# A change to a kernel

A Trainium2 kernel in raw Bass. Each change is traced through the code before it is run; then its result is given, and at the end why.

## The inputs

From the reference program:

~~~python
kernel_name = 'mk_seq_preln_d2_jaxref_r4_515e0a'
~~~

The reference program's inputs, by name, type and shape:

~~~text
L0_attn_x: float32 [4, 1024, 256]
L0_attn_W_in: float32 [256, 1024]
L0_attn_W_A: float32 [512, 16]
L0_attn_W_B: float32 [512, 16]
L0_attn_W_C: float32 [512, 16]
L0_attn_W_out: float32 [512, 256]
L0_attn_norm_w: float32 [512]
L0_ffn_gate_w: float32 [8, 256]
L0_ffn_gate_b: float32 [8]
L0_ffn_w1: float32 [8, 256, 512]
L0_ffn_b1: float32 [8, 512]
L0_ffn_w2: float32 [8, 512, 256]
L0_ffn_b2: float32 [8, 256]
L1_attn_W_qkv: float32 [768, 256]
L1_attn_W_o: float32 [256, 256]
L1_ffn_Wr: float32 [256, 16]
L1_ffn_Wg: float32 [16, 256, 128]
L1_ffn_Wu: float32 [16, 256, 128]
L1_ffn_Wd: float32 [16, 128, 256]
L1_ffn_Sg: float32 [256, 256]
L1_ffn_Su: float32 [256, 256]
L1_ffn_Sd: float32 [256, 256]
~~~

## The kernel

This version passes the check below. Parts that the changes do not touch are left out, as marked.

~~~python
import concourse.bass as bass
from concourse import mybir
from contextlib import ExitStack
FP32 = mybir.dt.float32
FP32R = mybir.dt.float32r
BF16 = mybir.dt.bfloat16
U32 = mybir.dt.uint32
ALU = mybir.AluOpType
ACT = mybir.ActivationFunctionType
AXX = mybir.AxisListType.X
P = 128
H = P // 2
BATCH, SEQ, DM = 4, 1024, 256
TOK = BATCH * SEQ
NT = TOK // P
TPB = SEQ // P
KD = DM // P
LN_EPS = 1e-5
DI, NS = 512, 16
KI = DI // P
NH, HD = 16, 16
RMS_EPS = 1.1920929e-07
class Chain:
    def __init__(self, eng, sem, per_tile):
        self.eng, self.sem, self.per, self.k, self.base = eng, sem, per_tile, 0, 0
    def at(self, t):
        assert self.k in (0, self.per), (self.k, self.per)
        self.base, self.k = t * self.per, 0
    def step(self, ins):
        ins.then_inc(self.sem, 1)
        self.k += 1
        return ins
    def wait(self):
        self.eng.wait_ge(self.sem, self.base + self.k)
    def link(self, ins):
        self.step(ins)
        self.wait()
def wait_apart(eng, const_ready, *waits):
    values = [(s, v if isinstance(v, int) else eng.compute_val(v)) for s, v in waits if not isinstance(v, int) or v > 0]
    eng.wait_ge(const_ready, 6)
    for s, v in values:
        eng.wait_ge(s, v)
def wait(eng, sem, value):
    if not isinstance(value, int) or value > 0:
        eng.wait_ge(sem, value)
def nothing(t, k, s):
    pass
def pipeline(eng, tiles, stages, unroll=2, order=None):
    interleaved(eng, tiles, [(s, stages[s]) for s in (order or range(len(stages)))], unroll)
def interleaved(eng, tiles, steps, unroll=2):
    lags = max(lag for lag, _ in steps)
    first = -(-(lags + 2) // unroll) * unroll
    def at(tau):
        for lag, step in steps:
            if 0 <= tau - lag < tiles:
                step(tau - lag, (tau - lag) // unroll, (tau - lag) % unroll)
    for tau in range(first):
        at(tau)
    with eng.Fori(first // unroll, tiles // unroll) as turn:
        for r in range(unroll):
            for lag, step in steps:
                d = r - lag
# ... lines 63 to 81 stand in the diff
    with nc.Block() as block:
        @block.gpsimd
        def _(pool):
            fills = ((ident, 0.0), (neg_tri, -1.0), (neg_suf, -1.0), (neg_one, -1.0), (one, 1.0),
                     (ones_row, 1.0), (mhalf, -0.5), (causal4, 1.0), (neg_mid1, 0.0))
            for tile, value in fills:
                nc.gpsimd.memset(tile[:], value).then_inc(made, 1)
            pool.wait_ge(made, len(fills))
            nc.gpsimd.affine_select(out=ident[:], in_=ident[:], compare_op=ALU.not_equal, fill=1.0, base=0,
                                    pattern=[[-1, P]], channel_multiplier=1).then_inc(ready, 1)
            nc.gpsimd.affine_select(out=neg_tri[:], in_=neg_tri[:], compare_op=ALU.is_ge, fill=0.0, base=0,
                                    pattern=[[1, P]], channel_multiplier=-1).then_inc(ready, 1)
            nc.gpsimd.affine_select(out=neg_suf[:], in_=neg_suf[:], compare_op=ALU.is_gt, fill=0.0, base=0,
                                    pattern=[[-1, P]], channel_multiplier=1).then_inc(ready, 1)
            nc.gpsimd.affine_select(out=causal4[:], in_=causal4[:], compare_op=ALU.is_ge, fill=0.0, base=0,
                                    pattern=[[0, 4], [1, P]], channel_multiplier=-1).then_inc(ready, 1)
            pool.wait_ge(ready, 4)
            nc.gpsimd.tensor_copy(neg_mid0[:], neg_tri[:]).then_inc(made, 1)
            nc.gpsimd.tensor_copy(neg_mid1[:, H:P], neg_tri[:, H:P]).then_inc(made, 1)
            pool.wait_ge(made, len(fills) + 2)
            nc.gpsimd.tensor_scalar(neg_mid0[0:32, :], neg_tri[0:32, :], 1.0, None, ALU.add).then_inc(made, 1)
            for p0, p1 in ((0, 32), (32, 64), (64, 96)):
                nc.gpsimd.tensor_scalar(neg_mid1[p0:p1, H:P], neg_tri[p0:p1, H:P], 1.0, None, ALU.add).then_inc(made, 1)
            pool.wait_ge(made, len(fills) + 6)
            nc.gpsimd.tensor_copy(neg_own[:, 0:H], neg_mid0[:, 0:H]).then_inc(ready, 1)
            nc.gpsimd.tensor_copy(neg_own[:, H:P], neg_mid1[:, H:P]).then_inc(ready, 1)
            pool.wait_ge(ready, 6)
    return c
CAP = TOK + P
G = 2
NG = NT // G
def front(nc, sb, pb, sem, c, x_in, w_in_dram, w_abc_dram, w_out_dram, norm_w_dram, x1_dram, w_gate_dram, gate_b_dram,
          gathered, kept, E, fetch):
    ident, mhalf, one, neg_one, causal4 = c["ident"], c["mhalf"], c["one"], c["neg_one"], c["causal4"]
# ... lines 116 to 121 left out
    best_all, pos_f_all, moved = kept["best_at"], kept["pos_f"], kept["moved"]
    w_in = sb("w_in", [P, KD, 2 * DI])
    w_abc = sb("w_abc", [P, KI, 3 * NS])
    w_out = sb("w_out", [P, KI, DM])
    norm_w = sb("norm_w", [P, KI])
    w_gate = sb("w_gate", [P, KD, E])
    gate_b = sb("gate_b", [P, E])
# ... lines 129 to 177 left out
    row = sb("row", [P, B4, E])
# ... lines 179 to 202 left out
    ps_s = pb("ps_s", [P, B4, P])
# ... lines 204 to 209 left out
    w_in_loaded, w_abc_loaded, w_out_loaded, w_gate_loaded, w_steps, zeroed, set_up = (sem("p_" + n) for n in (
# ... lines 211 to 238 left out
    def live(ch):
        return 0 <= ch < C
    with nc.Block() as block:
# ... lines 242 to 276 left out
        def _(pool):
# ... lines 278 to 312 left out
            nc.gpsimd.affine_select(out=earlier[:], in_=earlier[:], compare_op=ALU.is_gt, fill=0.0, base=0,
                                    pattern=[[1, P]], channel_multiplier=-1).then_inc(set_up, 1)
# ... lines 315 to 346 left out
        def _(dve):
# ... lines 348 to 404 left out
            def add(q, b):
# ... lines 406 to 456 left out
            def weights(r):
# ... lines 458 to 571 left out
        def _(act):
# ... lines 573 to 605 left out
            def exp_sums(q):
# ... lines 607 to 609 left out
                nc.scalar.activation(e_inv[:].rearrange("p b n -> p (b n)"), ps_cum[:, 0:S4], ACT.Exp,
                                     scale=-1.0).then_inc(exps_ready, 1)
# ... lines 612 to 937 left out
def run_experts(nc, sb, pb, sem, c, name, E, gathered, outputs, kept, up, down, weights, late):
    ident = c["ident"]
    n_list = 2 * NT + E - 1
    width, w_up, b_up = up
# ... lines 942 to 966 left out
    def live(t):
        return 0 <= t < n_list
# ... lines 969 to 1080 left out
def project_qkv(nc, sb, pb, sem, c, x_dram, outputs, kept, sum_dram, w_qkv_dram, rope_dram, qkt_dram, v_dram):
# ... lines 1082 to 1085 left out
    QK = 2 * DM
    NB = 4
    HI = HD // 2
    w = sb("w_qkv", [P, KD, 3 * DM])
    w_qk = sb("d_w_qk", [P, KD, NB, P])
    rope = sb("d_rope", [P, TPB, 2 * HD])
# ... lines 1092 to 1112 left out
     rstd_ready, xn_ready, xnt_done, xnt_ready, qk_done, v_done, v_ready, by_ready, sum_ready, hi_ready, lo_ready) = (
# ... lines 1114 to 1118 left out
    gathered = c["moved"]["d_gathered"]
# ... lines 1120 to 1124 left out
    def live(g):
        return 0 <= g < groups
    with nc.Block() as block:
        @block.sync
        def _(sp):
# ... lines 1130 to 1138 left out
            def store_qk(g):
                s = g % 2
                for n in range(NB):
                    which, odd = n // 2, n % 2
                    def turned(part):
                        first = part * QK + which * DM
# ... lines 1145 to 1167 left out
        def _(pool):
# ... lines 1169 to 1178 left out
            def add_turned(g, which):
# ... lines 1180 to 1184 left out
                nc.gpsimd.tensor_tensor(qk[:, 2 * which + 1, :], by[:, s, which, 2, :], by[:, s, which, 3, :], ALU.add).then_inc(sum_ready, 1)
# ... lines 1186 to 1197 left out
        def _(dve):
            dve.wait_ge(rope_loaded, 16)
            for i, first in ((0, 0), (1, HD + 1)):
                nc.vector.tensor_copy(spread[:, i].rearrange("p c (h d) -> p c h d", d=HI),
                                      rope[:, :, first:first + HD - 1:2].unsqueeze(2).broadcast_to([P, TPB, NH, HI])).then_inc(spread_ready, 1)
            def add_experts(g):
                s = g % 2
                dve.wait_ge(x_loaded[s], 16 * (g // 2) + 16)
                dve.wait_ge(gathered[s], 32 * J * (g // 2) + 32 * J)
                wait(dve, x2_stored[s], 16 * (g // 2))
                prob = kept["prob"]
                for j in range(J):
                    nc.vector.scalar_tensor_tensor(out=part[:, j, :], in0=ye[:, s, j, 0, :], scalar=prob[:, J * g + j, 0:1],
                                                   in1=x_t[:, s, j, :], op0=ALU.mult, op1=ALU.add).then_inc(part_ready, 1)
                for j in range(J):
                    dve.wait_ge(part_ready, J * g + j + 1)
                    nc.vector.scalar_tensor_tensor(out=x2[:, s, j, :], in0=ye[:, s, j, 1, :], scalar=prob[:, J * g + j, 1:2],
                                                   in1=part[:, j, :], op0=ALU.mult, op1=ALU.add).then_inc(x2_ready, 1)
# ... lines 1216 to 1222 left out
                nc.vector.tensor_scalar(var_eps[:], mean_var[:, :, 1], LN_EPS, None, ALU.add).then_inc(var_ready, 1)
            def normalise(g):
                dve.wait_ge(rstd_ready, g + 1)
                wait(dve, xnt_done, KD * g)
                for j in range(J):
                    nc.vector.tensor_scalar(xn[:, j, :], x2[:, g % 2, j, :], mean_var[:, j, 0:1], rstd[:, j:j + 1],
                                            ALU.subtract, ALU.mult).then_inc(xn_ready, 1)
# ... lines 1230 to 1286 left out
        def _(pe):
# ... lines 1288 to 1292 left out
            def transpose_x(g):
                wait(pe, xnt_ready, KD * g)
                for kd in range(KD):
                    for j in range(J):
                        if kd == 0:
                            pe.wait_ge(xn_ready, J * g + j + 1)
# ... lines 1299 to 1321 left out
PAIRS = NH // 2
RINGQ = 4
QW = 2 * P
SUM_ROW = HD
def attention(nc, sb, pb, sem, c, qkt_dram, v_dram, heads_dram, inv_dram, fetch):
    ident = c["ident"]
    pairs = BATCH * PAIRS
    NC = TPB
    VR = HD + 1
    KS = 4 * HD
    STC = 4 * P
    area = sum((NC - kc) * P for kc in range(NC))
    NST = area // STC
    MAX_ROW = 96
    ks = sb("t_ks", [P, 2 * RINGQ, SEQ], FP32R)
# ... lines 1337 to 1344 stand in the diff
    att = sb("t_att", [P, 2, 2 * QW])
    ps_s = [pb(f"t_ps_s{i}", [P, NC * P]) for i in range(2)]
# ... lines 1347 to 1353 stand in the diff
    order = [[(0, 0)], [(0, 1)], [(1, 1)], [(2, 1)], [(3, 1)], [(4, 1)], [(1, 0), (3, 0)], [(2, 0), (6, 1)], [(5, 1), (7, 1)]]
    chunks, place, diagonals = [], {}, []
    for n, together in enumerate(order):
        pieces, col = [], 0
        for kc, h in together:
            q0, width = region[kc, h]
            pieces.append((kc, q0, col, width))
# ... lines 1361 to 1363 left out
            col += width
        chunks.append(pieces)
    mask_at = {kc: n for n, (kc, _, _) in enumerate(diagonals)}
    lanes = []
    for g in range(4):
        full, part = [], []
        for head, quarter in ((0, 3 - g), (1, g)):
            for kc in range(2 * quarter + 2):
                q0 = max(quarter * QW, kc * P)
                width = (quarter + 1) * QW - q0
# ... lines 1374 to 1380 stand in the diff
    sums_loaded, inv_ready, inv_stored = sem("t_sums_loaded"), sem("t_inv_ready"), sem("t_inv_stored")
    zeroed, q_zeroed, filled, set_up = sem("t_zeroed"), sem("t_q_zeroed"), sem("t_filled"), sem("t_set_up")
    qk_loaded = [sem(f"t_qk_loaded{s}") for s in range(RINGQ)]
    row_loaded = [sem(f"t_row_loaded{s}") for s in range(RINGQ)]
    stored = [sem(f"t_stored{s}") for s in range(2)]
    (v_loaded, vs_ready, s_done, unit_ready, maxt_done, neg_ready, st_done, exp_ready, masked, av_done, att_ready) = (
        sem("t_" + n) for n in ("v_loaded", "vs_ready", "s_done", "unit_ready", "maxt_done", "neg_ready", "st_done",
                                "exp_ready", "masked", "av_done", "att_ready"))
    def live(p):
        return 0 <= p < pairs
    with nc.Block() as block:
        @block.sync
        def _(sp):
            def load(p):
                s, first = p % RINGQ, (p % PAIRS) * 2 * HD
                cols = bass.ts(p // PAIRS, SEQ)
                wait(sp, st_done, NX * (p - RINGQ) + NX)
                for part in range(4):
                    for dst, which, hl in ((qs, 0, part % 2), (ks, 1, part // 2)):
                        rows = hl * 2 * DM + which * DM + first
                        sp.dma_start(dst[part * HD:(part + 1) * HD, 2 * s:2 * s + 2, :].bitcast(FP32),
                                     qkt_dram[rows:rows + 2 * HD, cols].rearrange("(h d) t -> d h t", h=2)).then_inc(qk_loaded[s], 16)
            def load_v(b):
                wait(sp, vs_ready, b)
                sp.dma_start(v_raw[:], v_dram[bass.ts(b, SEQ), :].rearrange("(c p) d -> p c d", p=P)).then_inc(v_loaded, 16)
# ... lines 1406 to 1412 stand in the diff
                             neg_max[:, p % 2, :].bitcast(FP32)).then_inc(row_loaded[s], 16)
            def store(p):
                sp.wait_ge(att_ready, p + 1)
                sp.dma_start(heads_dram[p], att[:, p % 2, :]).then_inc(stored[p % 2], 16)
# ... lines 1417 to 1437 left out
                sp.wait_ge(stored[s], 16 * (pairs // 2))
            sp.wait_ge(inv_stored, 16 * (BATCH - 1))
        @block.gpsimd
        def _(pool):
# ... lines 1442 to 1453 stand in the diff
                wait(pool, av_done, NR * PAIRS * (b - 1))
                for kc in range(NC):
                    last = nc.gpsimd.tensor_copy(vs[:, b % 2, kc, :, 0:HD], v_raw[:, kc, :].rearrange("p (h d) -> p h d", d=HD))
                last.then_inc(vs_ready, 1)
            def mask(p):
                for head in range(2):
                    for kc, n, at in diagonals:
                        pool.wait_ge(exp_ready, NX * p + NST * head + n + 1)
                        diag = probs[:, p % 2, head, at:at + P]
                        nc.gpsimd.affine_select(out=diag, in_=diag, compare_op=ALU.is_ge, fill=0.0, base=0,
                                                pattern=[[1, P]], channel_multiplier=-1).then_inc(masked, 1)
# ... lines 1465 to 1469 left out
        @block.vector
        def _(dve):
            nc.vector.memset(ps_o[:], 0.0).then_inc(filled, 1)
            nc.vector.memset(row_max[:], 0.0).then_inc(filled, 1)
# ... lines 1474 to 1486 stand in the diff
        def _(act):
            def negate(p):
                act.wait_ge(maxt_done, p + 1)
                if p >= 2:
                    act.wait_ge(row_loaded[(p - 2) % RINGQ], 16 * ((p - 2) // RINGQ + 1))
                nc.scalar.activation(neg_max[:, p % 2, :], ps_max[:], ACT.Copy, scale=-1.0).then_inc(neg_ready, 1)
            def exponentials(p, i):
# ... lines 1494 to 1496 left out
                base = (i % NST) * STC
                nc.scalar.activation(probs[:, p % 2, i // NST, base:base + STC], ps_st[i % 2][:], ACT.Exp,
                                     scale=HD ** -0.5).then_inc(exp_ready, 1)
# ... lines 1500 to 1504 left out
            for tick in range(pairs + 3):
                if tick == 4:
                    fetch(act)
# ... lines 1508 to 1510 left out
                    if i == 3 and live(tick - 1):
                        negate(tick - 1)
                    if i == NX - 2 and live(tick - 3):
                        take_out(tick - 3)
# ... lines 1515 to 1521 stand in the diff
                wait(pe, unit_ready, NU * p + i - 1)
                width = (qc + 1) * P
# ... lines 1524 to 1531 stand in the diff
                wait(pe, neg_ready, p)
                nc.tensor.transpose(ps_max[:], row_max[:, p % 2, :], ident[:]).then_inc(maxt_done, 1)
            def chunk(p, i):
                at = 2 * (p % RINGQ) + i // NST
                if i == 0:
                    pe.wait_ge(row_loaded[p % RINGQ], 16 * (p // RINGQ + 1))
                wait(pe, exp_ready, NX * p + i - 1)
                for kc, q0, col, width in chunks[i % NST]:
                    last = nc.tensor.matmul(ps_st[i % 2][:, col:col + width], ks[:, at, kc * P:(kc + 1) * P], qs[:, at, q0:q0 + width],
                                            start=True, stop=True)
                last.then_inc(st_done, 1)
            def average(p, r):
# ... lines 1544 to 1546 left out
                steps = [lane[r] for lane in lanes]
                pe.wait_ge(exp_ready, NX * p + max(NST * head + place[kc, q0 // STC][0] + 1 for head, kc, q0, *_ in steps))
                masks = [NC * head + mask_at[kc] + 1 for head, kc, q0, *_ in steps if q0 == kc * P]
                if masks:
                    pe.wait_ge(masked, 2 * NC * p + max(masks))
                for g, (head, kc, q0, width, col) in enumerate(steps):
                    _, at, first = place[kc, q0 // STC]
                    at += q0 - first
                    last = nc.tensor.matmul(ps_o[32 * g:32 * g + VR, col:col + width],
                                            vs[:, (p // PAIRS) % 2, kc, 2 * (p % PAIRS) + head, :],
                                            probs[:, p % 2, head, at:at + width],
                                            start=(r == 0), stop=(r == NR - 1), skip_group_check=True)
                last.then_inc(av_done, 1)
            def keep_busy(i, width):
# ... lines 1561 to 1569 stand in the diff
                        chunk(tick - 2, i)
                    elif tick < 2 and i < NU:
                        keep_busy(i, 2 * P)
                    if i == 2 and live(tick - 1):
                        transpose_max(tick - 1)
                    if i < NU and live(tick):
# ... lines 1576 to 1584 left out
def back(nc, sb, pb, sem, c, E, heads_dram, inv_dram, res_dram, gathered, w_o_dram, w_gate_dram, total, xnt,
         kept, fetch):
    ident, mhalf = c["ident"], c["mhalf"]
    tile_list, best, soft, soft_best = kept["tiles"], kept["best"], kept["soft"], kept["soft_best"]
    best_all, pos_f_all, moved = kept["best_at"], kept["pos_f"], kept["moved"]
    n_list = 2 * NT + E - 1
    R, X = 3, 5
# ... lines 1592 to 1610 left out
    row = sb("k_row", [P, G, E])
# ... lines 1612 to 1646 left out
    def live(g):
        return 0 <= g < NG
    with nc.Block() as block:
        @block.sync
        def _(sp):
# ... lines 1652 to 1673 left out
            sp.wait_ge(set_up, 10)
            for e in range(E):
                sp.dma_start(gathered[E * CAP + e * P:E * CAP + (e + 1) * P, :], zeros[:]).then_inc(padded, 16)
            sp.wait_ge(list_ready, 1)
            for e0 in range(0, E, 4):
                rows = nc.values_load_multi_w_load_instructions(
                    pad_row[0:1, e0:e0 + 4], engines=[sp.engine], min_val=0, max_val=(E - 1) * CAP + TOK,
                    skip_runtime_bounds_check_because="a row is a region's start and a count of at most all tokens")[1]
                for at in rows:
                    sp.dma_start(gathered[bass.ds(at, P), :], zeros[:]).then_inc(padded, 16)
            sp.wait_ge(padded, 32 * E)
        @block.gpsimd
        def _(pool):
            for tile, value in ((zeros, 0.0), (one_e, 1.0), (earlier, 1.0), (all_ones, 1.0), (both, 0.0)):
                nc.gpsimd.memset(tile[:], value).then_inc(set_up, 1)
            for tile, step, n in ((experts, 1, E), (free_row, CAP, E), (region, CAP, E)):
                nc.gpsimd.iota(tile[:], pattern=[[step, n]], base=0, channel_multiplier=0,
                               allow_small_or_imprecise_dtypes=True).then_inc(set_up, 1)
            nc.gpsimd.iota(place_no[:], pattern=[[0, 1]], base=0, channel_multiplier=1,
                           allow_small_or_imprecise_dtypes=True).then_inc(set_up, 1)
            pool.wait_ge(set_up, 9)
            nc.gpsimd.affine_select(out=earlier[:], in_=earlier[:], compare_op=ALU.is_gt, fill=0.0, base=0,
# ... lines 1696 to 1701 stand in the diff
                    pool.wait_ge(pos_ready, g + 1)
                for i in range(2):
                    nc.gpsimd.indirect_dma_start(
                        out=gathered[:, :], out_offset=bass.IndirectOffsetOnAxis(ap=pos[:, g * G + j, i:i + 1], axis=0),
                        in_=xn[:, g % X, j, :], in_offset=None).then_inc(scattered[g % X], 16)
# ... lines 1707 to 1716 left out
        def _(dve):
            norm_chain = Chain(dve, ln_steps, 2 * G)
# ... lines 1719 to 1723 left out
            def scale(g):
                dve.wait_ge(x_loaded[g % R], 80 * (g // R) + 80)
                wait(dve, wo_done, g - 1)
                nc.vector.tensor_tensor(scaled[:, g % 2], headst[:, g % R], inv_t[:, g % R], ALU.mult).then_inc(scaled_ready, 1)
            def add_res(g):
                dve.wait_ge(wo_done, g + 1)
                nc.vector.tensor_tensor(total[:, g * G:(g + 1) * G], res[:, g % R], ps_wo[g % 2][:], ALU.add).then_inc(x_ready, 1)
            def measure(g):
# ... lines 1732 to 1739 left out
                nc.vector.tensor_scalar(var_eps[:, g % 2], mean_var[:, g % 2, :, 1], LN_EPS, None, ALU.add).then_inc(var_ready, 1)
            def centre(g):
                dve.wait_ge(rstd_ready, g + 1)
                wait(dve, xn_ready, G * (g - 1))
                nc.vector.scalar_tensor_tensor(out=bias[:, g % 2], in0=mean_var[:, g % 2, :, 0], scalar=-1.0, in1=rstd[:, g % 2],
                                               op0=ALU.mult, op1=ALU.mult).then_inc(bias_ready, 1)
            def choose(g):
# ... lines 1747 to 1764 left out
                nc.vector.tensor_tensor(both[:, 0:G], hot[:, :, 0, :], hot[:, :, 1, :], ALU.add).then_inc(both_ready, 1)
            def place(g):
                place_chain.at(g)
                dve.wait_ge(rank_done, g + 1)
                wait(dve, row_ready, 2 * g)
                nc.vector.tensor_tensor(row[:], free_row[:].unsqueeze(1).broadcast_to([P, G, E]),
                                        ps_rank[:, 0:G * E].rearrange("p (j e) -> p j e", e=E), ALU.add).then_inc(row_ready, 1)
                dve.wait_ge(row_ready, 2 * g + 1)
                nc.vector.tensor_tensor(free_row[:], free_row[:], ps_rank[:, G * E:(G + 1) * E], ALU.add).then_inc(row_ready, 1)
                place_chain.link(nc.vector.tensor_tensor(hot_row[:], hot[:], row[:].unsqueeze(2).broadcast_to([P, G, 2, E]), ALU.mult))
                place_chain.link(nc.vector.reduce_sum(pos_f_all[:, g * G:(g + 1) * G, :], hot_row[:], AXX))
# ... lines 1776 to 1781 stand in the diff
                    add_res(tick)
# ... lines 1783 to 1792 stand in the diff
                if live(tick - 2):
                    place(tick - 2)
            chain = Chain(dve, list_steps, 11)
            chain.at(0)
# ... lines 1797 to 1799 left out
            chain.link(nc.vector.tensor_scalar(count_i[:], count[:], float(P - 1), None, ALU.add))
            chain.link(nc.vector.tensor_scalar(count_i[:], count_i[:], P.bit_length() - 1, None, ALU.logical_shift_right))
            chain.link(nc.vector.tensor_copy(n_tiles[:], count_i[:]))
            chain.step(nc.vector.tensor_scalar(room[:], n_tiles[:], -float(P), float(CAP), ALU.mult, ALU.add))
            chain.link(nc.vector.tensor_tensor_scan(end[:], one_e[:], n_tiles[:], 0.0, ALU.mult, ALU.add))
            chain.link(nc.vector.tensor_scalar(passed[:, 0], end[:], place_no[:], None, ALU.is_le))
            chain.link(nc.vector.tensor_tensor(passed[:, 1], passed[:, 0], room[:], ALU.mult))
            chain.link(nc.vector.reduce_sum(sums_of[:], passed[:], AXX))
            nc.vector.tensor_scalar(entry[:, 0:1], sums_of[:, 0:1], float(E - 1), None, ALU.min).then_inc(entry_ready, 1)
            nc.vector.scalar_tensor_tensor(out=entry[:, 1:2], in0=place_no[:], scalar=float(P), in1=sums_of[:, 1:2], op0=ALU.mult,
                                           op1=ALU.add).then_inc(entry_ready, 1)
# ... lines 1811 to 1816 left out
        def _(act):
            def normalise(g):
# ... lines 1819 to 1821 left out
                for j in range(G):
                    nc.scalar.activation(xn[:, g % X, j, :], total[:, g * G + j, :], ACT.Identity, bias=bias[:, g % 2, j:j + 1],
                                         scale=rstd[:, g % 2, j:j + 1]).then_inc(xn_ready, 1)
# ... lines 1825 to 1837 left out
        def _(pe):
            def attend(g):
                pe.wait_ge(scaled_ready, g + 1)
                wait(pe, x_ready, g - 1)
                for j in range(G):
                    for kd in range(KD):
                        last = nc.tensor.matmul(ps_wo[g % 2][:, j, :], scaled[:, g % 2, kd, j * P:(j + 1) * P], w_o[:, kd, :],
                                                start=(kd == 0), stop=(kd == KD - 1))
                last.then_inc(wo_done, 1)
            def turn_x(g):
                wait(pe, xt_ready, g - 1)
                for j in range(G):
                    pe.wait_ge(xn_ready, G * g + j + 1)
# ... lines 1851 to 1861 left out
            def rank(g):
                pe.wait_ge(both_ready, g + 1)
                tiles = both[:].rearrange("p j e -> p (j e)")
                nc.tensor.matmul(ps_rank, earlier[:], tiles, start=True, stop=False)
                for j in range(1, G + 1):
# ... lines 1867 to 1875 stand in the diff
                    rank(tick - 2)
                if live(tick - 1):
                    if tick == 1:
                        pe.wait_ge(w_loaded, 16)
# ... lines 1880 to 1884 left out
def finish(nc, sb, pb, sem, c, outputs, kept, total, xnt, weights, out_dram):
    w_up, w_down, w_loaded = weights
    FS = w_up.shape[2] // 2
    FB = FS // P
    R = 3
# ... lines 1890 to 1899 left out
    gathered = [sem(f"f_came{s}") for s in range(R)]
    stored = [sem(f"f_stored{s}") for s in range(2)]
    def live(g):
        return 0 <= g < NG
    with nc.Block() as block:
        @block.gpsimd
        def _(pool):
            for g in range(NG):
                wait(pool, two_added, G * (g - R + 1))
                for j in range(G):
                    for i in range(2):
                        nc.gpsimd.indirect_dma_start(
                            out=ye[:, g % R, j, i, :], out_offset=None, in_=outputs[:, :],
                            in_offset=bass.IndirectOffsetOnAxis(ap=kept["pos"][:, g * G + j, i:i + 1], axis=0)).then_inc(gathered[g % R], 16)
        @block.vector
        def _(dve):
# ... lines 1916 to 1922 left out
            def combine(g):
                dve.wait_ge(gathered[g % R], 32 * G * (g // R) + 32 * G)
                for j in range(G):
                    t = g * G + j
                    nc.vector.scalar_tensor_tensor(out=total[:, t, :], in0=ye[:, g % R, j, 0, :], scalar=kept["prob"][:, t, 0:1],
                                                   in1=total[:, t, :], op0=ALU.mult, op1=ALU.add).then_inc(one_added, 1)
                for j in range(G):
                    t = g * G + j
                    dve.wait_ge(one_added, t + 1)
                    nc.vector.scalar_tensor_tensor(out=total[:, t, :], in0=ye[:, g % R, j, 1, :], scalar=kept["prob"][:, t, 1:2],
                                                   in1=total[:, t, :], op0=ALU.mult, op1=ALU.add).then_inc(two_added, 1)
# ... lines 1934 to 1936 left out
                nc.vector.tensor_tensor(y[:, g % 2], total[:, g * G:(g + 1) * G, :], ps_y[g % 2][:], ALU.add).then_inc(y_ready, 1)
# ... lines 1938 to 1984 left out
def build(nc, x, w_in, w_abc, w_out, norm_w, gate_w, gate_b, w1, b1, w2, b2, w_qkv, w_o, rope, w_route, w_gu, w_d,
          sg, su, sd, out):
    E0, E1 = gate_w.shape[1], w_route.shape[1]
    H0, F1 = w1.shape[2], w_d.shape[1]
# ... lines 1989 to 1992 left out
    def phase(build_it, *args, **more):
        with ExitStack() as own:
            def own_sem(n):
                s = own.enter_context(nc.semaphore(n))
                used.append(s.num)
                return s
            build_it(nc, lambda n, s, d=FP32: own.enter_context(nc.sbuf_tensor(n, s, d)),
                     lambda n, s, d=FP32: own.enter_context(nc.psum_tensor(n, s, d)),
                     own_sem, *args, **more)
    def router_keep(own, name, E):
        sb = lambda n, s, d=FP32: own.enter_context(nc.sbuf_tensor(name + n, s, d))
        return {"E": E, "pos": sb("pos_all", [P, NT, 2], U32), "prob": sb("prob_all", [P, NT, 2]),
                "tiles": sb("tile_list", [1, 2, 2 * NT + E - 1], U32), "best_at": sb("best_all", [P, NT, 2]),
                "pos_f": sb("pos_f_all", [P, NT, 2]), "moved": sb("moved", [P, E]), "shift": sb("shift", [P, NT, 2]),
                "experts": sb("experts", [P, E])}
    x1_dram, x2_dram, v_dram = (scratch(n, [TOK, DM]) for n in ("x1_dram", "x2_dram", "v_dram"))
    headst_dram = scratch("headst_dram", [BATCH * PAIRS, P, 2 * QW])
    inv_dram = scratch("inv_dram", [BATCH * PAIRS, 4, 2 * QW])
    qkt_dram = scratch("qkt_dram", [4 * DM, TOK])
    gathered = [scratch(f"gathered{i}_dram", [E * (CAP + P), DM]) for i, E in enumerate((E0, E1))]
    outputs = [scratch(f"outputs{i}_dram", [(2 * NT + E - 1) * P, DM]) for i, E in enumerate((E0, E1))]
# ... lines 2014 to 2034 stand in the diff
                pool.sem_clear(range(min(used), max(used) + 1))
        wsb = lambda n, s, d=FP32: whole.enter_context(nc.sbuf_tensor(n, s, d))
        wgu_sb = wsb("wgu_sb", [P, KD, E1 * 2 * F1])
        phase(attention, c, qkt_dram, v_dram, headst_dram, inv_dram, lambda eng: load_moe1_up(eng, moe1_loaded, wgu_sb, w_gu))
        wd_sb = wsb("wd_sb", [P, F1 // P, E1 * DM])
        kept = router_keep(whole, "r1_", E1)
        kept.update(best=wsb("r1_best", [P, NT, 8]), soft=wsb("r1_soft", [P, NT, E1]), soft_best=wsb("r1_soft_best", [P, NT, 2]),
                    sum=wsb("r1_soft_sum", [P, NT]), inv=wsb("r1_soft_inv", [P, NT]), here=wsb("r1_here", [P, 2 * NT, E1]),
                    steps=Chain(nc.vector, sem("r1_settled"), 8))
        total = wsb("whole_sum", [P, NT, DM])
        xnt_all = wsb("xnt_all", [P, KD, TOK])
        shared = wsb("w_shared_up", [P, KD, 2 * sg.shape[1]]), wsb("w_shared_down", [P, sg.shape[1] // P, DM]), sem("shared_loaded")
        phase(back, c, E1, headst_dram, inv_dram, x2_dram, gathered[1], w_o, w_route, total, xnt_all, kept,
              lambda eng: (load_moe1_down(eng, moe1_loaded, wd_sb, w_d), load_shared(eng, shared, sg, su, sd)))
        phase(run_experts, c, "m1_", E1, gathered[1], outputs[1], kept, (2 * F1, wgu_sb, None), (F1 // P, wd_sb, None),
              (moe1_loaded, 16 * (KD + 1)), lambda dve, i: settle(dve, nc, kept, i))
        phase(finish, c, outputs[1], kept, total, xnt_all, shared, flat(out))
def settle(dve, nc, kept, i):
    steps, E = kept["steps"], kept["E"]
    here, picks = kept["here"][:], kept["best_at"][:].rearrange("p t i -> p (t i)")
    if i == 5:
        steps.at(0)
        steps.step(nc.vector.tensor_tensor(here, kept["experts"][:].unsqueeze(1).broadcast_to([P, 2 * NT, E]),
                                           picks.unsqueeze(2).broadcast_to([P, 2 * NT, E]), ALU.is_equal))
    if i == 7:
        steps.wait()
        steps.step(nc.vector.tensor_tensor(here, here, kept["moved"][:].unsqueeze(1).broadcast_to([P, 2 * NT, E]), ALU.mult))
    if i == 9:
        steps.wait()
        steps.step(nc.vector.reduce_sum(kept["shift"][:].rearrange("p t i -> p (t i)"), here, AXX))
    if i == 11:
        steps.wait()
        steps.link(nc.vector.tensor_tensor(kept["shift"][:], kept["shift"][:], kept["pos_f"][:], ALU.add))
        steps.step(nc.vector.tensor_copy(kept["pos"][:], kept["shift"][:]))
    if i == 13 and "soft" in kept:
        steps.step(nc.vector.reduce_sum(kept["sum"][:], kept["soft"][:], AXX))
    if i == 15 and "soft" in kept:
        steps.wait()
        steps.link(nc.vector.reciprocal(kept["inv"][:], kept["sum"][:]))
        steps.step(nc.vector.tensor_tensor(kept["prob"][:], kept["soft_best"][:], kept["inv"][:].unsqueeze(2).broadcast_to([P, NT, 2]), ALU.mult))
    if i == 17:
        steps.wait()
def load_moe0(eng, loaded, w1_sb, w1, w2_sb, w2, b1_sb, b1, b2_sb, b2):
    H0 = w1.shape[2]
    for j in range(KD):
        eng.dma_start(w1_sb[:, j, :].rearrange("p (e h) -> p e h", h=H0),
                     w1[:, j * P:(j + 1) * P, :].rearrange("e p h -> p e h")).then_inc(loaded, 16)
    for j in range(H0 // P):
        eng.dma_start(w2_sb[:, j, :].rearrange("p (e h) -> p e h", h=DM),
                     w2[:, j * P:(j + 1) * P, :].rearrange("e p h -> p e h")).then_inc(loaded, 16)
    for dst, src in ((b1_sb, b1), (b2_sb, b2)):
        eng.dma_start(dst[:], src.rearrange("e h -> (e h)").partition_broadcast(P)).then_inc(loaded, 16)
    return 16 * (KD + H0 // P + 2)
def load_shared(eng, weights, sg, su, sd):
    w_up, w_down, loaded = weights
    FS = sg.shape[1]
    eng.dma_start(w_up[:, :, 0:FS], sg.rearrange("(k p) n -> p k n", p=P)).then_inc(loaded, 16)
    eng.dma_start(w_up[:, :, FS:2 * FS], su.rearrange("(k p) n -> p k n", p=P)).then_inc(loaded, 16)
    eng.dma_start(w_down[:], sd.rearrange("(k p) n -> p k n", p=P)).then_inc(loaded, 16)
# ... lines 2094 to 2097 left out
def load_moe1_down(eng, loaded, wd_sb, w_d):
    eng.dma_start(wd_sb[:, 0, :].rearrange("p (e h) -> p e h", h=DM), w_d.rearrange("e p h -> p e h")).then_inc(loaded, 16)
_OUTS = [((4, 1024, 256), 'float32')]
def kernel(**inputs):
# ... lines 2102 to 2109 left out
    rope = _np.concatenate([_np.repeat(cos, 2, axis=1), _np.stack([-sin, sin], axis=-1).reshape(SEQ, HD)], axis=1)
    laid_out = {
# ... lines 2112 to 2117 left out
        "rope": _np.tile(rope.astype(_np.float32), (BATCH, 1)),
# ... lines 2119 to 2123 left out
    for name, value in laid_out.items():
        value = _np.ascontiguousarray(value)
        arrays[f"in_{name}_dram"] = value
        args.append(nc.dram_tensor(f"in_{name}_dram", value.shape, _mybir.dt.from_np(value.dtype), kind="ExternalInput").ap())
    for i, (shape, dtype) in enumerate(_OUTS):
        args.append(nc.dram_tensor(f"out_{i}_dram", shape, _mybir.dt.from_np(_np.dtype(dtype)), kind="ExternalOutput").ap())
# ... lines 2130 to 2132 left out
~~~

## The check

Each version is built for the chip and then run in the instruction-level simulator with its race detector on. The run must end, and the outputs must be finite and agree with the reference within bounds. A version can fail by a data race, a semaphore race, a deadlock, NaN or inf, wrong values, a read of memory that it has not written, or a refusal by the build. The simulator fills memory that was never written with NaN and refuses most reads of bytes that still belong to an earlier tile.

## Change 1, to the kernel above

~~~diff
--- before.py
+++ after.py
@@ -63,19 +63,19 @@
                 step(turn * unroll + d, turn + d // unroll, d % unroll)
     for tau in range(tiles, tiles + lags):
         at(tau)
-def constants(nc, sb, sem):
+def constants(nc, sb, early, sem):
     c = {}
     c["ident"] = ident = sb("ident", [P, P])
-    c["neg_tri"] = neg_tri = sb("neg_tri", [P, P])
-    c["neg_suf"] = neg_suf = sb("neg_suf", [P, P])
-    c["neg_mid0"] = neg_mid0 = sb("neg_mid0", [P, P])
-    c["neg_mid1"] = neg_mid1 = sb("neg_mid1", [P, P])
-    c["neg_own"] = neg_own = sb("neg_own", [P, P])
-    c["neg_one"] = neg_one = sb("neg_one", [P, 1])
     c["one"] = one = sb("one", [P, 1])
     c["ones_row"] = ones_row = sb("ones_row", [1, P])
     c["mhalf"] = mhalf = sb("mhalf", [P, 4])
     c["causal4"] = causal4 = sb("causal4", [P, 4, P])
+    c["neg_tri"] = neg_tri = early("neg_tri", [P, P])
+    c["neg_suf"] = neg_suf = early("neg_suf", [P, P])
+    c["neg_mid0"] = neg_mid0 = early("neg_mid0", [P, P])
+    c["neg_mid1"] = neg_mid1 = early("neg_mid1", [P, P])
+    c["neg_own"] = neg_own = early("neg_own", [P, P])
+    c["neg_one"] = neg_one = early("neg_one", [P, 1])
     made = sem("const_filled")
     ready = sem("const_ready")
     c["ready"] = ready
@@ -1337,8 +1337,8 @@
     qs = sb("t_qs", [P, 2 * RINGQ, SEQ], FP32R)
     v_raw = sb("t_v_raw", [P, NC, DM])
     vs = sb("t_vs", [P, 2, NC, NH, VR])
-    later = sb("t_later", [P, P], BF16)
-    ident_b = sb("t_ident_b", [P, P], BF16)
+    later = sb("t_later", [P, NC * P], BF16)
+    seen = sb("t_seen", [P, 2, NC * P], BF16)
     row_max = sb("t_row_max", [P, 2, 2 * NC])
     neg_max = sb("t_neg_max", [2 * NC, 2, P], FP32R)
     probs = sb("t_probs", [P, 2, 2, area])
@@ -1347,7 +1347,7 @@
     ps_st = [pb(f"t_ps_st{i}", [P, STC]) for i in range(2)]
     ps_max = pb("t_ps_max", [2 * NC, P])
     ps_o = pb("t_ps_o", [P, 2 * QW])
-    units = [u for i in range(NC) for u in ((0, NC - 1 - i), (1, i))]
+    units = [[u for i in range(NC) for u in ((0, NC - 1 - i), (1, i))], [u for i in range(NC) for u in ((0, i), (1, NC - 1 - i))]]
     HALF = NC // 2
     region = {(kc, h): (max(kc, HALF * h) * P, (HALF * (h + 1) - max(kc, HALF * h)) * P)
               for kc in range(NC) for h in range(kc // HALF, 2)}
@@ -1374,7 +1374,7 @@
                 (full if width == QW else part).append((head, kc, q0, width, head * QW + q0 - quarter * QW))
         lanes.append(full + part)
     NR = len(lanes[0])
-    NU = len(units)
+    NU = len(units[0])
     NX = 2 * NST
     avg_at = {0: (0,), 2: (1,), 4: (2,), 6: (3,), 7: (4,), 9: (5,), 11: (6,), 13: (7,), 15: (8,), 16: (9,)}
     sums = v_raw[:, 0:BATCH - 1, 0:P]
@@ -1406,7 +1406,7 @@
             def row(p):
                 s = p % RINGQ
                 if p == 0:
-                    sp.wait_ge(filled, 6)
+                    sp.wait_ge(filled, 5)
                     sp.wait_ge(q_zeroed, 1)
                 sp.wait_ge(neg_ready, p + 1)
                 sp.dma_start(qs[MAX_ROW:MAX_ROW + 1, 2 * s:2 * s + 2, :].bitcast(FP32).rearrange("o h (c q) -> o (h c) q", c=NC),
@@ -1442,12 +1442,10 @@
             nc.gpsimd.memset(qs[KS:P].bitcast(FP32), 0.0).then_inc(q_zeroed, 1)
             pool.wait_ge(q_zeroed, 1)
             nc.gpsimd.memset(later[:], 0.0).then_inc(filled, 1)
-            nc.gpsimd.memset(ident_b[:], 0.0).then_inc(filled, 1)
             nc.gpsimd.memset(vs[:], 1.0).then_inc(filled, 1)
-            pool.wait_ge(filled, 6)
-            nc.gpsimd.affine_select(out=later[:], in_=later[:], compare_op=ALU.is_ge, fill=-1.0e30, base=0,
-                                    pattern=[[-1, P]], channel_multiplier=1).then_inc(set_up, 1)
-            nc.gpsimd.affine_select(out=ident_b[:], in_=ident_b[:], compare_op=ALU.not_equal, fill=1.0, base=0,
+            pool.wait_ge(filled, 5)
+            last_keys = later[:, (NC - 1) * P:]
+            nc.gpsimd.affine_select(out=last_keys, in_=last_keys, compare_op=ALU.is_ge, fill=-1.0e30, base=0,
                                     pattern=[[-1, P]], channel_multiplier=1).then_inc(set_up, 1)
             def values(b):
                 pool.wait_ge(v_loaded, 16 * b + 16)
@@ -1474,13 +1472,16 @@
             nc.vector.memset(ks[KS:P].bitcast(FP32), 0.0).then_inc(zeroed, 1)
             dve.wait_ge(zeroed, 1)
             nc.vector.memset(ks[MAX_ROW:MAX_ROW + 1].bitcast(FP32), 1.0).then_inc(filled, 1)
-            dve.wait_ge(filled, 6)
+            dve.wait_ge(set_up, 1)
             for p in range(pairs):
                 wait(dve, maxt_done, p - 1)
-                for i, (head, qc) in enumerate(units):
+                for i, (head, qc) in enumerate(units[p % 2]):
                     dve.wait_ge(s_done, NU * p + i + 1)
-                    nc.vector.reduce_max(row_max[:, p % 2, head * NC + qc:head * NC + qc + 1],
-                                         ps_s[i % 2][:, 0:(qc + 1) * P], AXX).then_inc(unit_ready, 1)
+                    width = (qc + 1) * P
+                    at = head * NC + qc
+                    nc.vector.tensor_tensor_reduce(out=seen[:, i % 2, 0:width], in0=ps_s[i % 2][:, 0:width],
+                                                   in1=later[:, NC * P - width:], scale=1.0, scalar=-3.0e38, op0=ALU.add,
+                                                   op1=ALU.max, accum_out=row_max[:, p % 2, at:at + 1]).then_inc(unit_ready, 1)
             dve.wait_ge(sums_loaded, 16 * (BATCH - 1))
             nc.vector.reciprocal(sums, sums).then_inc(inv_ready, 1)
         @block.scalar
@@ -1515,7 +1516,7 @@
         @block.tensor
         def _(pe):
             def unit(p, i):
-                head, qc = units[i]
+                head, qc = units[p % 2][i]
                 at = 2 * (p % RINGQ) + head
                 if i == 0:
                     pe.wait_ge(qk_loaded[p % RINGQ], 128 * (p // RINGQ + 1))
@@ -1524,8 +1525,7 @@
                 for k0 in range(0, width, STC):
                     k1 = min(k0 + STC, width)
                     last = nc.tensor.matmul(ps_s[i % 2][:, k0:k1], qs[0:MAX_ROW, at, qc * P:(qc + 1) * P], ks[0:MAX_ROW, at, k0:k1],
-                                            start=True, stop=k1 < width)
-                last = nc.tensor.matmul(ps_s[i % 2][:, qc * P:width], ident_b[:], later[:], start=False, stop=True)
+                                            start=True, stop=True)
                 last.then_inc(s_done, 1)
             def transpose_max(p):
                 pe.wait_ge(unit_ready, NU * p + NU)
@@ -1561,9 +1561,8 @@
                 nc.tensor.matmul(ps_st[i % 2][:, 0:width], ident[:], c["causal4"][:, 0:width // P, :], start=True, stop=True)
             for i in range(6):
                 keep_busy(i, 4 * P)
-            pe.wait_ge(filled, 6)
+            pe.wait_ge(filled, 5)
             pe.wait_ge(q_zeroed, 1)
-            pe.wait_ge(set_up, 2)
             for tick in range(pairs + 3):
                 for i in range(NX):
                     if live(tick - 2):
@@ -1696,6 +1695,7 @@
                                     pattern=[[1, P]], channel_multiplier=-1).then_inc(set_up, 1)
             def rsqrt(g):
                 pool.wait_ge(var_ready, g + 1)
+                wait(pool, xn_ready, G * (g - 1))
                 nc.gpsimd.tensor_tensor(rstd[:, g % 2], var_eps[:, g % 2], mhalf[:, 0:G], ALU.pow).then_inc(rstd_ready, 1)
             def scatter(g, j):
                 if j == 0:
@@ -1776,6 +1776,7 @@
                 nc.vector.tensor_copy(pos[:, g * G:(g + 1) * G, :], pos_f_all[:, g * G:(g + 1) * G, :]).then_inc(pos_ready, 1)
             scale(0)
             invert()
+            scale(1)
             dve.wait_ge(set_up, 10)
             for tick in range(NG + 2):
                 if live(tick):
@@ -1783,10 +1784,10 @@
                     measure(tick)
                 if live(tick - 2):
                     choose(tick - 2)
-                if live(tick + 1):
-                    scale(tick + 1)
                 if live(tick):
                     centre(tick)
+                if live(tick + 2):
+                    scale(tick + 2)
                 if tick == NG + 1:
                     nc.vector.tensor_tensor(soft[:], logits[:], best[:, :, 0:1].broadcast_to([P, NT, E]), ALU.subtract).then_inc(shifted_ready, 1)
                     nc.vector.tensor_tensor(soft_best[:], best[:, :, 0:2], best[:, :, 0:1].broadcast_to([P, NT, 2]), ALU.subtract).then_inc(shifted_ready, 1)
@@ -1867,9 +1868,10 @@
                     last = nc.tensor.matmul(ps_rank[:, j * E:], all_ones[:], tiles[:, 0:(G + 1 - j) * E], start=False, stop=(j == G))
                 last.then_inc(rank_done, 1)
             pe.wait_ge(w_o_loaded, 32)
+            attend(0)
             for tick in range(NG + 2):
-                if live(tick):
-                    attend(tick)
+                if live(tick + 1):
+                    attend(tick + 1)
                 if live(tick - 1):
                     turn_x(tick - 1)
                 if live(tick - 2):
@@ -2014,21 +2016,23 @@
     with ExitStack() as whole:
         keep = lambda n, s, d=FP32: whole.enter_context(nc.sbuf_tensor(n, s, d))
         sem = lambda n: whole.enter_context(nc.semaphore(n))
-        c = constants(nc, keep, sem)
         moe0_loaded, moe1_loaded = sem("moe0_loaded"), sem("moe1_loaded")
-        c["moved"] = {n: [sem(f"{n}{s}") for s in range(2)] for n in ("r0_scattered", "d_gathered", "r1_scattered", "f_gathered")}
         x_in = flat(x)
-        kept = router_keep(whole, "r0_", E0)
-        with ExitStack() as weights:
-            wsb = lambda n, s, d=FP32: weights.enter_context(nc.sbuf_tensor(n, s, d))
-            w1_sb, w2_sb = wsb("w1_sb", [P, KD, E0 * H0]), wsb("w2_sb", [P, H0 // P, E0 * DM])
-            b1_sb, b2_sb = wsb("b1_sb", [P, E0 * H0]), wsb("b2_sb", [P, E0 * DM])
-            fetch = lambda eng: load_moe0(eng, moe0_loaded, w1_sb, w1, w2_sb, w2, b1_sb, b1, b2_sb, b2)
-            phase(front, c, x_in, w_in, w_abc, w_out, norm_w, x1_dram, gate_w, gate_b, gathered[0], kept, E0, fetch)
-            kept.update(here=wsb("r0_here", [P, 2 * NT, E0]), steps=Chain(nc.vector, sem("r0_settled"), 5))
-            phase(run_experts, c, "m0_", E0, gathered[0], outputs[0], kept, (H0, w1_sb, b1_sb), (H0 // P, w2_sb, b2_sb),
-                  (moe0_loaded, 16 * (KD + H0 // P + 2)), lambda dve, i: settle(dve, nc, kept, i))
-        phase(project_qkv, c, x1_dram, outputs[0], kept, x2_dram, w_qkv, rope, qkt_dram, v_dram)
+        with ExitStack() as first:
+            early = lambda n, s, d=FP32: first.enter_context(nc.sbuf_tensor(n, s, d))
+            c = constants(nc, keep, early, sem)
+            c["moved"] = {n: [sem(f"{n}{s}") for s in range(2)] for n in ("r0_scattered", "d_gathered", "r1_scattered", "f_gathered")}
+            kept = router_keep(first, "r0_", E0)
+            with ExitStack() as weights:
+                wsb = lambda n, s, d=FP32: weights.enter_context(nc.sbuf_tensor(n, s, d))
+                w1_sb, w2_sb = wsb("w1_sb", [P, KD, E0 * H0]), wsb("w2_sb", [P, H0 // P, E0 * DM])
+                b1_sb, b2_sb = wsb("b1_sb", [P, E0 * H0]), wsb("b2_sb", [P, E0 * DM])
+                fetch = lambda eng: load_moe0(eng, moe0_loaded, w1_sb, w1, w2_sb, w2, b1_sb, b1, b2_sb, b2)
+                phase(front, c, x_in, w_in, w_abc, w_out, norm_w, x1_dram, gate_w, gate_b, gathered[0], kept, E0, fetch)
+                kept.update(here=wsb("r0_here", [P, 2 * NT, E0]), steps=Chain(nc.vector, sem("r0_settled"), 5))
+                phase(run_experts, c, "m0_", E0, gathered[0], outputs[0], kept, (H0, w1_sb, b1_sb), (H0 // P, w2_sb, b2_sb),
+                      (moe0_loaded, 16 * (KD + H0 // P + 2)), lambda dve, i: settle(dve, nc, kept, i))
+            phase(project_qkv, c, x1_dram, outputs[0], kept, x2_dram, w_qkv, rope, qkt_dram, v_dram)
         with nc.Block() as block:
             @block.gpsimd
             def _(pool):
~~~

### Trace

1. Hunks in order.
- `constants`: the six `neg_*` tiles move to the allocator `early`.
- Attention SBUF: `later` grows to [128,1024] bf16; `ident_b` goes; `seen` [128,2,1024] bf16 is new.
- `units`: two orders, chosen by `p % 2`; `NU` stays 16.
- `row`: wait on `filled` 6 to 5.
- Pool set-up: one memset and one `affine_select` go; the select acts on `later[:, 896:]`; `set_up` ends at 1.
- DVE: waits on `set_up` 1; `reduce_max` becomes `tensor_tensor_reduce` reading `ps_s`, `later`, writing `seen`, `row_max`.
- PE `unit`: new order; mask matmul removed; `stop=True`.
- PE prologue: `filled` 5; `set_up` wait removed.
- `back` Pool `rsqrt`: new wait on `xn_ready`.
- `back` DVE: `scale(1)` in the prologue; `scale(tick + 2)` after `centre`.
- `back` PE: `attend` runs one tick earlier.
- `build`: stack `first` holds the `neg_*` tiles and the `r0_` tensors, and closes after `project_qkv`.

2. Allocation. `constants` takes the `keep` tiles first and the `early` tiles after them. `kept.update(... sem("r0_settled"))` is a semaphore on `whole`, so no SBUF tensor of `whole` is allocated while `first` is open. After `first` closes, the printed attention, `back` and `finish` code uses `ident`, `causal4`, `mhalf`, all on `keep`. `kept` is rebound to `r1_` before `back`. Growth in attention per partition: `later` +1792, `seen` +4096, `ident_b` -256, total +5632 bytes. Freed: five 512-byte tiles plus 4, and `r0_` pos, prob, best, pos_f, shift at 256 each, `tile_list` 8·(63+E0), `moved` and `experts` at 4·E0 each, about 4.4 KiB. Net growth is near 1.1 KiB. E1 = 16 and F1 = 128 follow from the printed input shapes; the total is not formed here.

3. Count of `filled`. DVE: `ps_o`, `row_max`, `ks[MAX_ROW]` give 3. Pool: `later`, `vs` give 2. The total is 5, and SP, Pool and PE all wait for the full 5. `set_up` has one increment and one waiter at 1. Pool passes `wait_ge(filled, 5)` before the select, so DVE's `set_up` wait also covers the `row_max` memset and the `later` memset. PE no longer reads `later` or `ident_b`, so its `set_up` wait had nothing left to guard.

4. Mask values. Unit qc=0: width 128, `later[:, 896:1024]`, the triangle alone. qc=3: width 512, `later[:, 512:1024]`, 384 zero columns and then the triangle on the diagonal block. qc=7: the whole tile. The select keeps 0 where partition − column ≥ 0 and fills -1e30 elsewhere, as the identity matmul added before. The memset writes all 1024 columns, so no unwritten byte is read. The max starts from -3e38 and meets finite values.

5. PSUM groups. width 1024 gives k0=0 and 512, each one bank, each `start=True, stop=True`. No accumulation remains. One PSUM input (`ps_s`) and one SBUF input (`later`) respect the one-PSUM-input rule that the Trainium skill, PSUM — Partial Sum Buffer, states for VectorE. `accum_out` is the fp32 `row_max`; `seen` is a bf16 SBUF output never read. Whether the builder objects to this operand mix is not visible in the printed lines.

6. Is the write of `seen[:, i % 2]` ordered against the earlier write of the same slot? DVE unit i waits `s_done ≥ 16p+i+1`. PE unit i waited `unit_ready ≥ 16p+i-1`, the completion of DVE unit i−2, the previous writer of that slot. p=0,i=2: `unit_ready ≥ 1`, unit 0 done. p=5,i=0: ≥ 79, unit 14 of pair 4 done. p=31,i=15: ≥ 510. The same wait frees `ps_s[i % 2]`. `row_max[:, p % 2]` is guarded by `wait(dve, maxt_done, p - 1)`. Both orders list all 16 (head, qc) pairs, and PE and DVE index the same list; `transpose_max` waits `NU * p + NU`.

7. `scale(g)` early, slot `scaled[:, g % 2]`. It waits `wo_done ≥ g-1`, the end of `attend(g-2)`, the last reader. `scale(1)`: no wait, first use of slot 1. `scale(15)` at tick 13: `wo_done ≥ 14`. The increments of `scaled_ready` stay in order 0,1,2,…,15. It also waits `x_loaded[g % 3] ≥ 80*(g//3)+80`: g=2 needs slot 2 at 80, g=3 slot 0 at 160.

8. Can load g be issued by DVE tick g−2? With R=3, load g overwrites the slots of g−3: `res` is read by `add_res(g-3)` at tick g−3, `headst` and `inv_t` by `scale(g-3)` earlier. Both precede tick g−2 on DVE, so a wait on `x_ready ≥ g-2` is met. The SP load waits, lines 1652 to 1673, are left out, as is the body of `invert`.

9. `attend(g)` early, banks `ps_wo[g % 2]`. It waits `scaled_ready ≥ g+1` and `x_ready ≥ g-1`, the end of `add_res(g-2)`. attend 2 needs `scale(2)`, at the end of DVE tick 0, which needs of PE `wo_done ≥ 1` only. `add_res(1)` needs attend 1, already issued. In general `attend(t+1)` needs DVE tick t−1 up to `scale`, and that needs `choose(t-3)`, fed by `turn_x(t-3)` at PE tick t−2. `place(t-2)` at DVE tick t needs `rank(t-2)` at PE tick t, behind `attend(t+1)` and `turn_x(t-1)`, which depend on DVE tick t−1 and ACT only. Last: attend 15 at PE tick 14, `scale(15)` at DVE tick 13. Every edge points backward, so no cycle forms.

10. What order did the old schedule give that the new one loses? Before, `add_res(g)` waited on `attend(g)`, which followed `turn_x(g-2)` and its wait `xn_ready ≥ 2(g-2)+2`. So `rsqrt(g)` came after `normalise(g-2)`, the reader of `rstd[:, g % 2]`. Now `attend(g)` follows only `turn_x(g-3)`. The new `wait(pool, xn_ready, G * (g - 1))` restores it: g=2 waits 2, g=15 waits 28; g=0 gives −2 and g=1 gives 0, both skipped. `normalise(g-2)` needs `centre(g-2)` and so `rsqrt(g-2)`, earlier on Pool, so the wait can be met.

11. Other slots of parity g % 2. `bias`: `centre` waits `xn_ready ≥ G*(g-1)` itself. `var_eps[:, g % 2]` was read by `rsqrt(g-2)`, and `centre(g-2)` waited `rstd_ready ≥ g-1` earlier on DVE. `mean_var[:, g % 2]` is rewritten by `measure(g)` after `centre(g-2)` read it on the same engine. Is that read known complete? `bias_ready(g-2)` leads to `normalise(g-2)`, which `centre(g)` awaits only after `measure(g)`. Another chain exists: `centre(g-1)` at tick g−1 waits `xn_ready ≥ 2(g-2)`, which is `normalise(g-3)`, one short. `choose(g-2)` also comes after `measure(g)`. So no printed cross-engine chain covers this pair now. The Trainium skill, PSUM — Partial Sum Buffer, states that the VectorE queue is strict FIFO, and a whole tick of DVE instructions with chain waits on later DVE completions (`place_chain.link`, `row_ready`) lies between; the head of `measure`, lines 1732 to 1739, is left out. For g=2, tick 1 holds the `norm_chain` steps of `measure(1)` and its `var_ready`, awaited through `rstd_ready ≥ 2` in `centre(1)`, a DVE completion later than `centre(0)`. That orders the pair.

12. Weighing. No printed line gives a fault certain on every schedule. The semaphore counts agree, the mask matches, and the `back` waits form no cycle. Remaining risks, in order met: a build refusal for space or for the `tensor_tensor_reduce` operands, then a race in `back` behind lines left out. The riskiest new access is Pool's write of `rstd[:, g % 2]` under the earlier `attend`, closed by `wait(pool, xn_ready, G * (g - 1))`. The forecast is a pass.

Verdict before the run: it passes the check (chance of passing: 66 in 100).

### Result

The version passed the check.

## Why change 1 passed

A near version failed with a data race:

~~~text
RaceCondition: Single-core race (core 0)
WRITE(t_seen) without proper synchronization with prior op WRITE(t_seen) which is DVE instruction #1028, but this WRITE is only synchronized with DVE instructions through #1027.
[cut]
~~~

From that version to this one (the hunks that bear on the fault; 2 others are left out):

~~~diff
--- before.py
+++ after.py
@@ -1339,5 +1339,5 @@
     vs = sb("t_vs", [P, 2, NC, NH, VR])
     later = sb("t_later", [P, NC * P], BF16)
-    seen = sb("t_seen", [P, NC * P], BF16)
+    seen = sb("t_seen", [P, 2, NC * P], BF16)
     row_max = sb("t_row_max", [P, 2, 2 * NC])
     neg_max = sb("t_neg_max", [2 * NC, 2, P], FP32R)
@@ -1480,5 +1480,5 @@
                     width = (qc + 1) * P
                     at = head * NC + qc
-                    nc.vector.tensor_tensor_reduce(out=seen[:, 0:width], in0=ps_s[i % 2][:, 0:width],
+                    nc.vector.tensor_tensor_reduce(out=seen[:, i % 2, 0:width], in0=ps_s[i % 2][:, 0:width],
                                                    in1=later[:, NC * P - width:], scale=1.0, scalar=-3.0e38, op0=ALU.add,
                                                    op1=ALU.max, accum_out=row_max[:, p % 2, at:at + 1]).then_inc(unit_ready, 1)
~~~

The place that broke in the near version was the new scratch output of `tensor_tensor_reduce`. It is never read, yet every unit writes it on VectorE. The only wait per unit is `dve.wait_ge(s_done, NU * p + i + 1)`, and PE raises that after `wait(pe, unit_ready, NU * p + i - 1)`. So unit i is ordered after the completion of DVE unit i−2, not i−1. For p=0, i=2: `unit_ready ≥ 1`, unit 0 done, unit 1 not known done. The rule comes from the message: a VectorE write must be synchronized with the previous write of the same bytes, even one of its own.

The near version wrote `seen[:, 0:width]` of a single `[P, NC * P]` tile, so consecutive units overlapped. The message has that shape: the prior WRITE(t_seen) is DVE instruction #1028, synchronization reaches only #1027. The only printed writer of `seen` is this instruction, and the waits reach unit i−2, so the pair is two consecutive units. With `[P, 2, NC * P]` and `seen[:, i % 2, 0:width]`, the previous writer of a slot is unit i−2, also across pairs because `NU` is 16, and the `unit_ready` wait covers it.

In `back`, the earlier `attend` loses an order on `rstd`, which `wait(pool, xn_ready, G * (g - 1))` restores; no run of a version without it is shown.

On a chip. No chip run of this version is shown, and a pass in the simulator leaves that open.

The trace in hindsight. Step 6 decided it: it found that the previous writer of `seen[:, i % 2]` is unit i−2, covered by `unit_ready ≥ 16p+i-1`; 1, 79 and 510 recount correctly. Two sentences are false as written, and neither changes the verdict. Step 2 says no SBUF tensor of `whole` is allocated while `first` is open, but `constants(nc, keep, early, sem)` allocates its `keep` tiles inside `first`, ahead of the `early` tiles. Step 11 says no printed cross-engine chain covers the `mean_var` pair, but the chain it then gives, `var_ready` to `rsqrt` to `rstd_ready` in `centre(g-1)`, is printed and passes through Pool. Step 12 ranked the `rstd` write as riskiest; the near run shows that `seen`, which step 12 did not list, was a live risk, and no run shown tests the `rstd` wait. Steps 8 and 11 rested on left-out lines (SP load waits, `invert`, head of `measure`), and step 2 did not form the total. The pass settles, for the build and the simulator, the space total, the operand mix of `tensor_tensor_reduce`, and the `mean_var` reuse in `back`.

To carry over. When a change gives a VectorE instruction a new output tile, even a scratch one never read, find which earlier completion the waits in front of it actually reach; if they reach unit i−2 only, consecutive units must write different slots or have a wait or an explicit drain between them.
